# Rebalanced schedule around the first image's values, query maxima and outputs, and the second image's early scaling, exponentials and low parts, across the Scalar, Vector and Tensor engines

A Trainium2 kernel in raw Bass, reviewed for correctness before it was run.

## The reference

~~~python
import numpy as np
import jax
import jax.numpy as jnp
def _softmax(x, axis=-1):
    return jax.nn.softmax(x, axis=axis)
def _gelu(x):
    return jax.nn.gelu(x, approximate=True)
def _silu(x):
    return jax.nn.silu(x)
def _sigmoid(x):
    return jax.nn.sigmoid(x)
def _layernorm(x, axis=-1, eps=1e-05):
    m = jnp.mean(x, axis=axis, keepdims=True)
    v = jnp.var(x, axis=axis, keepdims=True)
    return (x - m) / jnp.sqrt(v + eps)
def _scatter_add(tgt, idx, src, axis=0):
    return tgt.at[idx].add(src)
def _segment_sum(src, seg, n):
    return jax.ops.segment_sum(src, seg, n)
kernel_name = 'mk_conv_seq_d2_conv_nhwc512_r2_66afb5'
def setup_inputs(seed: int=0):
    np.random.seed(seed)
    _w = jnp.asarray
    def _rec_inputs():
        import jax
        import jax.numpy as jnp
        _gk = jax.random.key(seed)
        x = -0.0002928 + 1 * jax.random.normal(jax.random.fold_in(_gk, 1), (2, 32, 32, 256), jnp.float32)
        return x
    x = _rec_inputs()
    def _L0_conv_setup():
        import jax, jax.numpy as jnp
        import numpy as np
        GROUPS = 32
        EPS = 1e-05
        def group_norm(x, gamma, beta):
            B, H, W, C = x.shape
            xg = x.reshape(B, H, W, GROUPS, C // GROUPS)
            mean = xg.mean(axis=(1, 2, 4), keepdims=True)
            var = xg.var(axis=(1, 2, 4), keepdims=True)
            xn = ((xg - mean) * jax.lax.rsqrt(var + EPS)).reshape(B, H, W, C)
            return xn * gamma + beta
        def conv1x1(x, w, b):
            return jnp.einsum('bhwc,cd->bhwd', x, w) + b
        key = jax.random.key(seed)
        ks = jax.random.split(key, 10)
        C = 256
        s = 1.0 / np.sqrt(C)
        inp = {'x': jax.random.normal(ks[0], (2, 32, 32, C), dtype=jnp.float32), 'gamma': jnp.ones((C,), jnp.float32), 'beta': jnp.zeros((C,), jnp.float32), 'wq': jax.random.normal(ks[1], (C, C), jnp.float32) * s, 'bq': jnp.zeros((C,), jnp.float32), 'wk': jax.random.normal(ks[2], (C, C), jnp.float32) * s, 'bk': jnp.zeros((C,), jnp.float32), 'wv': jax.random.normal(ks[3], (C, C), jnp.float32) * s, 'bv': jnp.zeros((C,), jnp.float32), 'wp': jax.random.normal(ks[4], (C, C), jnp.float32) * s, 'bp': jnp.zeros((C,), jnp.float32)}
        return inp
    _L0_conv_all = _L0_conv_setup()
    _L0_conv_in = {k: v for k, v in _L0_conv_all.items() if k in ('gamma', 'beta', 'wq', 'bq', 'wk', 'bk', 'wv', 'bv', 'wp', 'bp')}
    del _L0_conv_all
    def _L1_conv_setup():
        import jax, jax.numpy as jnp
        import numpy as np
        GROUPS = 32
        EPS = 1e-06
        key = jax.random.key(seed)
        ks = jax.random.split(key, 6)
        B, H, W, C = (4, 32, 32, 256)
        s = 1.0 / np.sqrt(C)
        return {'inputs': jax.random.normal(ks[0], (B, H, W, C), dtype=jnp.float32), 'gn_gamma': jnp.ones((C,), dtype=jnp.float32), 'gn_beta': jnp.zeros((C,), dtype=jnp.float32), 'wq': jax.random.normal(ks[1], (C, C), dtype=jnp.float32) * s, 'bq': jnp.zeros((C,), dtype=jnp.float32), 'wk': jax.random.normal(ks[2], (C, C), dtype=jnp.float32) * s, 'bk': jnp.zeros((C,), dtype=jnp.float32), 'wv': jax.random.normal(ks[3], (C, C), dtype=jnp.float32) * s, 'bv': jnp.zeros((C,), dtype=jnp.float32), 'wo': jax.random.normal(ks[4], (C, C), dtype=jnp.float32) * s, 'bo': jnp.zeros((C,), dtype=jnp.float32)}
    _L1_conv_all = _L1_conv_setup()
    _L1_conv_in = {k: v for k, v in _L1_conv_all.items() if k in ('gn_gamma', 'gn_beta', 'wq', 'bq', 'wk', 'bk', 'wv', 'bv', 'wo', 'bo')}
    del _L1_conv_all
    return {'x': x, 'L0_conv_gamma': _L0_conv_in['gamma'], 'L0_conv_beta': _L0_conv_in['beta'], 'L0_conv_wq': _L0_conv_in['wq'], 'L0_conv_bq': _L0_conv_in['bq'], 'L0_conv_wk': _L0_conv_in['wk'], 'L0_conv_bk': _L0_conv_in['bk'], 'L0_conv_wv': _L0_conv_in['wv'], 'L0_conv_bv': _L0_conv_in['bv'], 'L0_conv_wp': _L0_conv_in['wp'], 'L0_conv_bp': _L0_conv_in['bp'], 'L1_conv_gn_gamma': _L1_conv_in['gn_gamma'], 'L1_conv_gn_beta': _L1_conv_in['gn_beta'], 'L1_conv_wq': _L1_conv_in['wq'], 'L1_conv_bq': _L1_conv_in['bq'], 'L1_conv_wk': _L1_conv_in['wk'], 'L1_conv_bk': _L1_conv_in['bk'], 'L1_conv_wv': _L1_conv_in['wv'], 'L1_conv_bv': _L1_conv_in['bv'], 'L1_conv_wo': _L1_conv_in['wo'], 'L1_conv_bo': _L1_conv_in['bo']}
def reference(x, L0_conv_gamma, L0_conv_beta, L0_conv_wq, L0_conv_bq, L0_conv_wk, L0_conv_bk, L0_conv_wv, L0_conv_bv, L0_conv_wp, L0_conv_bp, L1_conv_gn_gamma, L1_conv_gn_beta, L1_conv_wq, L1_conv_bq, L1_conv_wk, L1_conv_bk, L1_conv_wv, L1_conv_bv, L1_conv_wo, L1_conv_bo):
    import jax
    import jax.numpy as jnp
    def _L0_conv_ref(x, gamma, beta, wq, bq, wk, bk, wv, bv, wp, bp):
        import jax, jax.numpy as jnp
        import numpy as np
        GROUPS = 32
        EPS = 1e-05
        def group_norm(x, gamma, beta):
            B, H, W, C = x.shape
            xg = x.reshape(B, H, W, GROUPS, C // GROUPS)
            mean = xg.mean(axis=(1, 2, 4), keepdims=True)
            var = xg.var(axis=(1, 2, 4), keepdims=True)
            xn = ((xg - mean) * jax.lax.rsqrt(var + EPS)).reshape(B, H, W, C)
            return xn * gamma + beta
        def conv1x1(x, w, b):
            return jnp.einsum('bhwc,cd->bhwd', x, w) + b
        B, H, W, C = x.shape
        N = H * W
        xn = group_norm(x, gamma, beta)
        q = conv1x1(xn, wq, bq).reshape(B, N, C)
        k = conv1x1(xn, wk, bk).reshape(B, N, C)
        v = conv1x1(xn, wv, bv).reshape(B, N, C)
        scale = 1.0 / jnp.sqrt(jnp.asarray(C, x.dtype))
        scores = jnp.einsum('bnc,bmc->bnm', q, k) * scale
        attn = jax.nn.softmax(scores, axis=-1)
        out = jnp.einsum('bnm,bmc->bnc', attn, v).reshape(B, H, W, C)
        return conv1x1(out, wp, bp) + x
    def _L1_conv_ref(inputs, gn_gamma, gn_beta, wq, bq, wk, bk, wv, bv, wo, bo):
        import jax, jax.numpy as jnp
        import numpy as np
        GROUPS = 32
        EPS = 1e-06
        B, H, W, C = inputs.shape
        xg = inputs.astype(jnp.float32).reshape(B, H, W, GROUPS, C // GROUPS)
        mean = jnp.mean(xg, axis=(1, 2, 4), keepdims=True)
        var = jnp.var(xg, axis=(1, 2, 4), keepdims=True)
        xg = (xg - mean) * jax.lax.rsqrt(var + EPS)
        x = xg.reshape(B, H, W, C) * gn_gamma + gn_beta
        q = jnp.einsum('bhwc,cd->bhwd', x, wq) + bq
        k = jnp.einsum('bhwc,cd->bhwd', x, wk) + bk
        v = jnp.einsum('bhwc,cd->bhwd', x, wv) + bv
        N = H * W
        q = q.reshape(B, N, C) * (1.0 / jnp.sqrt(jnp.float32(C)))
        k = k.reshape(B, N, C)
        v = v.reshape(B, N, C)
        scores = jnp.einsum('bnc,bmc->bnm', q, k)
        attn = jax.nn.softmax(scores.astype(jnp.float32), axis=-1).astype(q.dtype)
        out = jnp.einsum('bmc,bnm->bnc', v, attn)
        out = out.reshape(B, H, W, C)
        out = jnp.einsum('bhwc,cd->bhwd', out, wo) + bo
        return out + inputs
    def _gn(v, G=32, eps=1e-05):
        B_, H_, W_, C_ = v.shape
        g = v.reshape(B_, H_, W_, G, C_ // G)
        m = jnp.mean(g, axis=(1, 2, 4), keepdims=True)
        s = jnp.var(g, axis=(1, 2, 4), keepdims=True)
        return ((g - m) / jnp.sqrt(s + eps)).reshape(v.shape)
    def _ln_c(v, eps=1e-06):
        m = jnp.mean(v, axis=-1, keepdims=True)
        s = jnp.var(v, axis=-1, keepdims=True)
        return (v - m) / jnp.sqrt(s + eps)
    def _ln_t(v, eps=1e-05):
        m = jnp.mean(v, axis=-1, keepdims=True)
        s = jnp.var(v, axis=-1, keepdims=True)
        return (v - m) / jnp.sqrt(s + eps)
    def _to_tokens(v):
        B_, H_, W_, C_ = v.shape
        return v.reshape(B_, H_ * W_, C_)
    def _from_tokens(t, like):
        return t.reshape(like.shape)
    x = _L0_conv_ref(x, L0_conv_gamma, L0_conv_beta, L0_conv_wq, L0_conv_bq, L0_conv_wk, L0_conv_bk, L0_conv_wv, L0_conv_bv, L0_conv_wp, L0_conv_bp)
    x = _L1_conv_ref(x, L1_conv_gn_gamma, L1_conv_gn_beta, L1_conv_wq, L1_conv_bq, L1_conv_wk, L1_conv_bk, L1_conv_wv, L1_conv_bv, L1_conv_wo, L1_conv_bo)
    return x
_drawn_inputs = setup_inputs
def setup_inputs(seed=0):
    import zlib
    import numpy as np
    out = dict(_drawn_inputs(seed))
    spreads = {'L0_conv_gamma': (1.0, 0.2),
     'L0_conv_beta': (0.0, 0.1),
     'L0_conv_bq': (0.0, 0.66),
     'L0_conv_bk': (0.0, 0.8),
     'L0_conv_bv': (0.0, 0.1),
     'L0_conv_bp': (0.0, 0.1),
     'L1_conv_gn_gamma': (1.0, 0.2),
     'L1_conv_gn_beta': (0.0, 0.1),
     'L1_conv_bq': (0.0, 0.8),
     'L1_conv_bk': (0.0, 0.8),
     'L1_conv_bv': (0.0, 0.1),
     'L1_conv_bo': (0.0, 0.1)}
    factors = {}
    for name, (base, spread) in spreads.items():
        noise = np.random.default_rng([zlib.crc32(name.encode()), seed]).standard_normal(out[name].shape)
        drawn = base * np.exp(spread * noise) if base else spread * noise
        out[name] = jnp.asarray(drawn.astype(out[name].dtype))
    for name, factor in factors.items():
        out[name] = (out[name] * factor).astype(out[name].dtype)
    return out
~~~

## The kernel before

This version passed the check below.

Parts that the change does not touch are left out, as marked.

~~~python
from contextlib import ExitStack
import concourse.bass as bass
from concourse import mybir
F32 = mybir.dt.float32
F32R = mybir.dt.float32r
ALU = mybir.AluOpType
ACT = mybir.ActivationFunctionType
AX_X = mybir.AxisListType.X
P = 128
GROUPS = 32
EPS = (1e-5, 1e-6)
BANK = 512
VECTORS = ("gamma", "beta", "bv", "bq", "bk", "bp")
WIDE = VECTORS[3:6]
def two_attention_layers(nc, x, layers, vectors, out):
    IMAGES, N, C = x.shape
    LAYERS = len(layers)
    UNITS = IMAGES * LAYERS
    KC = C // P
    NB = N // P
    HALVES = N // BANK
    CHUNKS = UNITS * HALVES
    QB = BANK // P
    SQ = 32
    BLOCKS = BANK // SQ
    QUARTERS = P // SQ
    BY_PE = 1
    BY_KEYS = 5
    W_COPIES = 2 * QUARTERS
    PER_GROUP = C // GROUPS
    WX = C + 2
    VX = 2 * C + 2
    SCALE = C ** -0.5
    NV = len(VECTORS)
    NR = NB // 2
    TQ = KC * HALVES
    RING = 7
    TILES = 12
    MOVED = 16 * QUARTERS * KC
    P_TILES = 16
    assert C == 256 and N == 1024 and IMAGES == 2 and LAYERS == 2
    x_rows = x.rearrange("b (k p) c -> b p k c", k=NB)
    vectors_of_layer = vectors.rearrange("(a l v) c -> a l v c", a=1, v=NV)
# ... lines 44 to 69 left out
    between = nc.dram_tensor("between", [IMAGES, N, C], F32, kind="Internal").ap()
    with ExitStack() as ctx:
        def sb(name, shape, dt=F32, stack=ctx):
            return stack.enter_context(nc.sbuf_tensor(name, shape, dt))
        def ps(name):
            return ctx.enter_context(nc.psum_tensor(name, [P, BANK], F32))
        def sem(name):
            return ctx.enter_context(nc.semaphore(name))
# ... lines 78 to 97 left out
        V = [sb(f"V{i}", [P, NB, VX], F32R) for i in range(2)]
        w_row = sb("w_row", [P, NB])
        R = sb("R", [P, BANK])
# ... lines 101 to 106 left out
        S = sb("S", [P, TILES, BANK])
# ... lines 108 to 139 left out
        X = ps("X")
# ... lines 141 to 213 left out
        def wait_for_x_low(engine, v, quarters):
            if v < IMAGES:
                engine.wait_ge(dv_xl, v * TQ + quarters)
            else:
                engine.wait_ge(po_xl, (v - IMAGES) * TQ + quarters)
        block = ctx.enter_context(nc.Block())
        @block.sync
# ... lines 221 to 266 left out
        def _(pool):
# ... lines 268 to 324 left out
            def x_low(v, q):
                h, k = divmod(q, KC)
                cols = slice(h * BANK, (h + 1) * BANK)
                pool.wait_ge(ac_xh, v * TQ + q + 1)
                nc.gpsimd.tensor_tensor(xn_lo[:, k, cols], xraw[:, k, cols], xn_hi[:, k, cols].bitcast(F32),
                                        ALU.subtract).then_inc(po_xl, 1)
# ... lines 331 to 335 left out
            power(0)
            pool.wait_ge(dv_xl, TQ)
            weighted_rows(0)
            weighted_rows(1)
            pool.wait_ge(dv_ob, 1)
            for u in range(UNITS):
# ... lines 342 to 348 left out
                if 0 < u < UNITS - 1:
                    power(u + 1)
                    for q in range(TQ):
                        x_low(u + 1, q)
                for kb in range(NB):
                    p_low(2 * u + 1, kb)
        @block.scalar
        def _(act):
# ... lines 357 to 372 left out
            def Wx_high(l, k):
                bank = X[:, k * C:(k + 1) * C]
                act.wait_ge(pe_Wx, KC * (l + 1))
                nc.scalar.copy(Wx_hi[:, l, k, 0:C], bank).then_inc(ac_Wx, 1)
            def normalise(v, q):
                h, k = divmod(q, KC)
                act.wait_ge(dv_stat, stat(v, SHIFT, SHIFT_D))
                cols = slice(h * BANK, (h + 1) * BANK)
                nc.scalar.activation(xraw[:, k, cols], xraw[:, k, cols], ACT.Identity, bias=shift[:, k:k + 1],
                                     scale=gain[:, k:k + 1]).then_inc(ac_xn, 1)
            def xn_high(v, q):
                h, k = divmod(q, KC)
                cols = slice(h * BANK, (h + 1) * BANK)
                if v:
                    act.wait_ge(pe_S, v * 2 * NB)
                    act.wait_ge(ac_xn, (v - 1) * TQ + q + 1)
                    nc.scalar.copy(xn_hi[:, k, cols], xraw[:, k, cols]).then_inc(ac_xh, 1)
                else:
                    act.wait_ge(dv_stat, SHIFT)
                    nc.scalar.activation(xn_hi[:, k, cols], xraw[:, k, cols], ACT.Identity, bias=shift[:, k:k + 1],
                                         scale=gain[:, k:k + 1]).then_inc(ac_xh, 1)
            weight_transposed(0, 0)
            weight_transposed(0, 1)
            raw_rows(0)
            A_high(0, 0)
            for r in range(1, NR):
                raw_rows(r)
            A_high(0, 1)
            weight_transposed(0, 2)
            weight_transposed(1, 0)
            weight_transposed(1, 1)
            xn_high(0, 0)
            xn_high(0, 1)
            for k in range(KC):
                Wx_high(0, k)
            xn_high(0, 2)
            xn_high(0, 3)
            A_high(1, 0)
            def t_high(u, h, k):
                act.wait_ge(pe_t, u * TQ + h * KC + k + 1)
                if u == 0:
                    act.wait_ge(dv_att, k + 1)
                nc.scalar.activation(t_hi[:, k, h * BANK:(h + 1) * BANK], bank_of("t", u, h, k)[:], ACT.Identity,
                                     bias=att[:, u // IMAGES, U0 + k:U0 + k + 1]).then_inc(ac_t, 1)
            def v_high(u, m):
                if u >= 2:
                    act.wait_ge(pe_O, 2 * (u - 1) * QB)
                act.wait_ge(pe_V, u * NB + m + 1)
                nc.scalar.copy(V[u % 2][:, m, 0:C], bank_of("V", u, m)[:, 0:C]).then_inc(ac_V, 1)
            def score_copy(c, kb):
                if c * NB + kb >= TILES:
                    act.wait_ge(po_P, c * NB + kb - TILES + 1)
                act.wait_ge(pe_S, c * NB + kb + 1)
                nc.scalar.copy(S[:, tile_of(c, kb), :], bank_of("S", c, kb)[:]).then_inc(ac_S, 1)
            def exponentials(c, kb):
                if c > 1:
                    act.wait_ge(pe_O, (c - 1) * QB)
                act.wait_ge(dv_D, c * NB + kb + 1)
                tile = tile_of(c, kb)
                nc.scalar.activation(P_hi[:, exp_of(c, kb), :], S[:, tile, :], ACT.Exp)
                nc.scalar.activation(S[:, tile, :], S[:, tile, :], ACT.Exp).then_inc(ac_P, 1)
            t_high(0, 0, 0)
            t_high(0, 0, 1)
            weight_transposed(1, 2)
            A_high(1, 1)
            for k in range(KC):
                t_high(0, 1, k)
            for k in range(KC):
                Wx_high(1, k)
            for kb in range(NB):
                score_copy(0, kb)
            for m in range(NB):
                v_high(0, m)
            for kb in range(NB):
                score_copy(1, kb)
                if kb:
                    exponentials(0, kb - 1)
            exponentials(0, NB - 1)
            for q in range(TQ):
                normalise(1, q)
                if q:
                    xn_high(1, q - 1)
                if q == 2:
                    exponentials(1, 0)
            xn_high(1, TQ - 1)
            for kb in range(1, 6):
                if kb == 5:
                    t_high(1, 0, 0)
                exponentials(1, kb)
            t_high(1, 0, 1)
            for u in range(1, UNITS):
                before, first, second = 2 * u - 1, 2 * u, 2 * u + 1
                more = u < UNITS - 1
                for m in range(0 if u == 1 else 4, NB):
                    v_high(u, m)
                    if m == 5 or u == 1 and m == 2:
                        exponentials(before, 6 + m // 3)
                for kb in range(NB):
                    score_copy(first, kb)
                for kb in range(NB):
                    if kb in (2, 3):
                        t_high(u, 1, kb - 2)
                    exponentials(first, kb)
                for kb in range(NB):
                    score_copy(second, kb)
                if more:
                    for q in range(TQ):
                        normalise(u + 1, q)
                        if q:
                            xn_high(u + 1, q - 1)
                    xn_high(u + 1, TQ - 1)
                for kb in range(6):
                    if more and kb in (1, 2):
                        t_high(u + 1, 0, kb - 1)
                    exponentials(second, kb)
                    if more and kb >= 3:
                        v_high(u + 1, kb - 3)
                if more:
                    exponentials(second, 6)
                    v_high(u + 1, 3)
            for kb in range(6, NB):
                exponentials(CHUNKS - 1, kb)
        @block.vector
        def _(dve):
            nc.vector.memset(R[:, 0:P], 1.0).then_inc(dv_ones, 1)
            nc.vector.memset(minus_half[:], -0.5)
            nc.vector.memset(mv_turn[:], 0.0)
            nc.vector.memset(ones[:].bitcast(F32), 1.0)
            for v in V:
                nc.vector.memset(v[:, :, C:C + 2].bitcast(F32), 1.0)
            for l in range(LAYERS):
                nc.vector.memset(eps[:, l:l + 1], EPS[l])
                for wx in (Wx_hi, Wx_lo):
                    last = nc.vector.memset(wx[:, l, :, C + 1:WX].bitcast(F32), 0.0)
            last.then_inc(dv_const, 1)
            dve.wait_ge(dv_const, 1)
            def statistics_of(v, r):
                if v == 0:
                    dve.wait_ge(pe_xT, r + 1)
                    for k in range(KC):
                        last = nc.vector.bn_stats(bn[:, k, r, :], rows_bank(r)[:, 2 * k * P:2 * (k + 1) * P])
                    last.then_inc(dv_bn, 1)
                    return
                else:
                    wait_for_x_low(dve, v - 1, TQ)
                    dve.wait_ge(mv_x[v, 0 if v == 1 or r == 1 else r], MOVED)
                    nc.vector.transpose(xraw[:, :, 2 * r * P:2 * (r + 1) * P],
                                        moved[:, :, 2 * r:2 * r + 2].rearrange("p k i g c -> p k (i g c)")
                                        ).then_inc(dv_turn, 1)
                    dve.wait_ge(dv_turn, (v - 1) * NR + r + 1)
                for k in range(KC):
                    last = nc.vector.bn_stats(bn[:, k, r, :], xraw[:, k, 2 * r * P:2 * (r + 1) * P])
                last.then_inc(dv_bn, 1)
            def A_low(l, k):
                bank = ring[4 * l + k]
                dve.wait_ge(ac_A, KC * l + k + 1)
                nc.vector.scalar_tensor_tensor(A_lo[:, l, k, :], bank[:, 0:C], SCALE,
                                               A_hi[:, l, k, :].bitcast(F32), ALU.mult, ALU.subtract)
                nc.vector.scalar_tensor_tensor(Wx_lo[:, l, k, C:C + 1], bank[:, C:C + 1], SCALE,
                                               Wx_hi[:, l, k, C:C + 1].bitcast(F32), ALU.mult, ALU.subtract
                                               ).then_inc(dv_A, 1)
            def Wx_low(l, k):
                bank = X[:, k * C:(k + 1) * C]
                dve.wait_ge(ac_Wx, KC * (l + 1))
                nc.vector.tensor_tensor(Wx_lo[:, l, k, 0:C], bank, Wx_hi[:, l, k, 0:C].bitcast(F32), ALU.subtract
                                        ).then_inc(dv_Wx, 1)
            def attention_vector(l, n):
                bq, bk = (wide[:, l, WIDE.index(name), :] for name in ("bq", "bk"))
                dve.wait_ge(ld_wide[l], 16)
                nc.vector.tensor_tensor_reduce(out=products[:, l, n, :], in0=w_raw[l, "wk"][:, n, :] if n < KC else bk,
                                               in1=bq, scale=SCALE, scalar=0.0, op0=ALU.mult, op1=ALU.add,
                                               accum_out=att[:, l, n:n + 1]).then_inc(dv_att, 1)
            def output_biases():
                dve.wait_ge(pe_oa, 1)
                for l in range(LAYERS):
                    dve.wait_ge(ld_wide[l], 16)
                    last = nc.vector.tensor_tensor(out_bias[:, l, :], X[:, l * C:(l + 1) * C],
                                                   wide[:, l, WIDE.index("bp"), :], ALU.add)
                last.then_inc(dv_ob, 1)
            def channel_statistics(v):
                dve.wait_ge(dv_bn, v * NR + NR)
                for k in range(KC):
# ... lines 555 to 613 left out
            def normalise_first(q):
# ... lines 615 to 617 left out
                nc.vector.tensor_scalar(S[:, q, :], xraw[:, k, h * BANK:(h + 1) * BANK], gain[:, k:k + 1],
                                        shift[:, k:k + 1], ALU.mult, ALU.add).then_inc(dv_xn, 1)
            def xn_low(v, q):
                h, k = divmod(q, KC)
                cols = slice(h * BANK, (h + 1) * BANK)
                if v == 0:
                    dve.wait_ge(dv_xn, q + 1)
                dve.wait_ge(ac_xh, v * TQ + q + 1)
                normal = xraw[:, k, cols] if v else S[:, q, :]
                nc.vector.tensor_tensor(xn_lo[:, k, cols], normal, xn_hi[:, k, cols].bitcast(F32), ALU.subtract
# ... lines 628 to 641 left out
            for q in range(2):
                xn_low(0, q)
            for n in range(2):
                attention_vector(0, n)
            def t_low(u, h, k):
                dve.wait_ge(ac_t, u * TQ + h * KC + k + 1)
                cols = slice(h * BANK, (h + 1) * BANK)
                nc.vector.scalar_tensor_tensor(t_lo[:, k, cols], bank_of("t", u, h, k)[:],
# ... lines 650 to 658 left out
            def running_max(c, kb):
                dve.wait_ge(ac_S, c * NB + kb + 1)
                if kb > 1:
                    dve.wait_ge(dv_R, count_R(c, kb - 1))
                earlier = R[:] if kb > 1 else S[:, tile_of(c, 0), :]
                nc.vector.tensor_tensor(R[:], bank_of("S", c, kb)[:], earlier, ALU.max).then_inc(dv_R, 1)
            def query_maxima(c):
                dve.wait_ge(pe_R, c + 1)
                nc.vector.tensor_reduce(neg_max[:], X[:, :].rearrange("p (j n) -> p j n", j=QB), AX_X, ALU.max,
                                        negate=True).then_inc(dv_max, 1)
            def query_shift(c):
                dve.wait_ge(dv_V, c // 2 * NB + (c % 2 + 1) * QB)
                w = w_row[:, (c % 2) * QB:(c % 2 + 1) * QB]
                dve.wait_ge(dv_max, c + 1)
                nc.vector.tensor_tensor(neg_less[:], neg_max[:], w, ALU.subtract).then_inc(dv_shift, 1)
                dve.wait_ge(dv_shift, 2 * c + 1)
                nc.vector.tensor_tensor(neg_shift[:], neg_less[:], w, ALU.add).then_inc(dv_shift, 1)
            def maxima_to_all(c, meanwhile=lambda: None):
                half, quarter, n = 2 * SQ, SQ, c - BY_PE
                dve.wait_ge(dv_R, count_R(c, NB - 1))
                nc.vector.transpose(X[:], R[:]).then_inc(dv_fold, 1)
                dve.wait_ge(dv_fold, 7 * n + 1)
                nc.vector.tensor_reduce(folded[:, 0, :], X[:, :].rearrange("p (b n) -> p b n", n=SQ), AX_X, ALU.max,
                                        negate=True).then_inc(dv_fold, 1)
                dve.wait_ge(dv_fold, 7 * n + 2)
                meanwhile()
                at = [X[:, BLOCKS * m:BLOCKS * (m + 1)] for m in range(4)]
                nc.vector.tensor_copy(at[0][0:half], folded[half:P, 0, :]).then_inc(dv_fold, 1)
                dve.wait_ge(dv_fold, 7 * n + 3)
                nc.vector.tensor_tensor(folded[0:half, 1, :], at[0][0:half], folded[0:half, 0, :], ALU.min
                                        ).then_inc(dv_fold, 1)
                dve.wait_ge(dv_fold, 7 * n + 4)
                nc.vector.tensor_copy(at[1][0:quarter], folded[quarter:half, 1, :])
                nc.vector.tensor_copy(at[1][quarter:half], folded[0:quarter, 1, :]).then_inc(dv_fold, 1)
                dve.wait_ge(dv_fold, 7 * n + 5)
                nc.vector.tensor_tensor(at[2][0:half], at[1][0:half], folded[0:half, 1, :], ALU.min
                                        ).then_inc(dv_fold, 1)
                w = w_query[:, c % 2, :]
                dve.wait_ge(po_w, (c // 2 + 1) * W_COPIES)
                dve.wait_ge(dv_fold, 7 * n + 6)
                nc.vector.tensor_tensor(at[3][0:half], at[2][0:half], w, ALU.subtract).then_inc(dv_fold, 1)
                dve.wait_ge(dv_fold, 7 * n + 7)
                nc.vector.tensor_tensor(spread[0:half, :], at[3][0:half], w, ALU.add)
                nc.vector.tensor_tensor(spread[half:P, :], at[3][0:half], w, ALU.add).then_inc(dv_X, 1)
                dve.wait_ge(dv_X, 2 * n + 1)
                nc.vector.transpose(X[:], spread[:, :, None].to_broadcast([P, BLOCKS, SQ])).then_inc(dv_X, 1)
            def shifted(c, kb):
                if c < BY_PE:
                    dve.wait_ge(pe_M, c + 1)
                else:
                    dve.wait_ge(dv_X, 2 * (c - BY_PE) + 2)
                tile = S[:, tile_of(c, kb), :]
                nc.vector.tensor_tensor(tile, X[:], tile, ALU.add).then_inc(dv_D, 1)
            def output(c, j):
                n, bank = c * QB + j, bank_of("O", c, j)
                inv = row_inv[:, n % 2:n % 2 + 1]
                dve.wait_ge(pe_O, n + 1)
                nc.vector.reciprocal(inv, bank[:, C:C + 1]).then_inc(dv_inv, 1)
                dve.wait_ge(po_resid, n + 1)
                dve.wait_ge(dv_inv, n + 1)
                rows = xnat[:, (c // 2) % IMAGES, (c % 2) * QB + j, :]
                nc.vector.scalar_tensor_tensor(rows, bank[:, 0:C], inv, rows, ALU.mult, ALU.add).then_inc(dv_O, 1)
            for q in range(2, TQ):
                normalise_first(q)
                xn_low(0, q)
            for k in range(KC):
                Wx_low(0, k)
            for k in range(KC):
                t_low(0, 0, k)
            for k in range(KC):
                A_low(1, k)
            attention_vector(0, 2)
            for k in range(KC):
                t_low(0, 1, k)
            for k in range(KC):
                Wx_low(1, k)
            statistics_of(1, 0)
            for kb in range(1, NB):
                running_max(0, kb)
                if kb < NR:
                    statistics_of(1, kb)
                if kb == NR:
                    channel_statistics(1)
                if kb == NR + 1:
                    output_biases()
            for m in range(QB):
                v_low(0, m)
            query_maxima(0)
            query_shift(0)
            turn_statistics(1)
            for m in range(QB, NB):
                v_low(0, m)
                if m == QB:
                    turned_deviation(1)
                if m == QB + 1:
                    turned_variance(1)
                if m < NB - 1:
                    attention_vector(1, m - QB)
            shifted(0, 0)
            affine_map(1)
            shifted(0, 1)
            for kb in range(1, NB):
                running_max(1, kb)
                if kb < NB - 1:
                    shifted(0, kb + 1)
            maxima_to_all(1)
            for kb in range(2):
                shifted(1, kb)
            for q in range(2):
                xn_low(1, q)
            for kb in range(2, 4):
                shifted(1, kb)
            for q in range(2, TQ):
                xn_low(1, q)
            for kb in range(4, NB):
                shifted(1, kb)
            for j in range(QB):
                output(0, j)
                if j in (1, 3):
                    t_low(1, 0, j // 2)
            for u in range(1, UNITS):
                before, first, second = 2 * u - 1, 2 * u, 2 * u + 1
                more = u < UNITS - 1
                for m in range(NB):
                    v_low(u, m)
                    if u > 1 and m == 4:
                        shifted(before, 7)
                for kb in range(1, NB):
                    running_max(first, kb)
                    if more and kb in (4, 7):
                        statistics_of(u + 1, kb // 3 - 1)
                maxima_to_all(first)
                output(before, 0)
                for kb in range(4):
                    shifted(first, kb)
                output(before, 1)
                t_low(u, 1, 0)
                shifted(first, 4)
                t_low(u, 1, 1)
                shifted(first, 5)
                shifted(first, 6)
                shifted(first, 7)
                output(before, 2)
                output(before, 3)
                def statistics_again():
                    if more:
                        affine_map(u + 1)
                for kb in range(1, 5):
                    running_max(second, kb)
                if more:
                    statistics_of(u + 1, 2)
                running_max(second, 5)
                running_max(second, 6)
                if more:
                    statistics_of(u + 1, 3)
                    channel_statistics(u + 1)
                    turn_statistics(u + 1)
                running_max(second, 7)
                if more:
                    turned_deviation(u + 1)
                    turned_variance(u + 1)
                maxima_to_all(second, statistics_again)
                output(first, 0)
                shifted(second, 0)
                shifted(second, 1)
                if not more:
                    shifted(second, 2)
                    shifted(second, 3)
                output(first, 1)
                if more:
                    shifted(second, 2)
                    shifted(second, 3)
                    output(first, 2)
                    shifted(second, 4)
                    output(first, 3)
                    t_low(u + 1, 0, 0)
                    shifted(second, 5)
                    t_low(u + 1, 0, 1)
                    shifted(second, 6)
                else:
                    for kb in range(4, NB):
                        shifted(second, kb)
                    output(first, 2)
                    output(first, 3)
            for j in range(QB):
                output(CHUNKS - 1, j)
        @block.tensor
        def _(pe):
            def transpose_weight(l, n):
                name, bank = (("wq", ring[4]), ("wk", ring[5]), ("wv", ring[RING - 1] if l else X))[n]
                pe.wait_ge(ld_w[l, name], 16)
                if l and name == "wv":
                    pe.wait_ge(dv_stat, VARE)
                elif l:
                    pe.wait_ge(ac_wT, n + 1)
                elif name == "wv":
                    pe.wait_ge(dv_vec, 1)
                for kd in range(KC):
                    for kc in range(KC):
                        last = nc.tensor.transpose(bank[:, kd * C + kc * P:kd * C + (kc + 1) * P],
                                                   w_raw[l, name][:, kc, kd * P:(kd + 1) * P], ident[:])
                last.then_inc(pe_wT, 1)
            def A_product(l, mc):
                bank = ring[4 * l + mc]
                pe.wait_ge(ac_wT, 3 * l + 2)
                pe.wait_ge(po_bk, l + 1)
                for kd in range(KC):
                    last = nc.tensor.matmul(bank[:, 0:C + 1], wqT[:, l, kd, mc * P:(mc + 1) * P],
                                            wkT_bk[:, l, kd, :], start=(kd == 0), stop=(kd == KC - 1))
                last.then_inc(pe_A, 1)
            def Wx_product(l, mc):
                pe.wait_ge(ac_wT, 3 * l + 3)
                pe.wait_ge(ld_w[l, "wp"], 16)
# ... lines 872 to 891 left out
            def wait_for_bank(*tile):
# ... lines 893 to 900 left out
                if kind == "t":
                    pe.wait_ge(dv_t, at[0] * TQ + at[1] * KC + at[2] + 1)
                elif kind == "V":
                    pe.wait_ge(dv_V, at[0] * NB + at[1] + 1)
# ... lines 905 to 970 left out
                bank = bank_of("t", u, h, k)
                cols = slice(h * BANK, (h + 1) * BANK)
                mine = slice(k * P, (k + 1) * P)
                for kc in range(KC):
                    if k == 0:
                        wait_for_x_low(pe, u, h * KC + kc + 1)
                    nc.tensor.matmul(bank[:], A_lo[:, l, kc, mine], xn_hi[:, kc, cols], start=(kc == 0), stop=False)
                    nc.tensor.matmul(bank[:], A_hi[:, l, kc, mine], xn_lo[:, kc, cols], start=False, stop=False)
                    last = nc.tensor.matmul(bank[:], A_hi[:, l, kc, mine], xn_hi[:, kc, cols],
                                            start=False, stop=(kc == KC - 1))
                last.then_inc(pe_t, 1)
            def values(u, m):
                l = u // IMAGES
                wait_for_bank("V", u, m)
                wait_for_x_low(pe, u, (m // QB + 1) * KC)
                bank = bank_of("V", u, m)[:, 0:WX]
                rows = slice(m * P, (m + 1) * P)
                for kc in range(KC):
                    nc.tensor.matmul(bank, xn_lo[:, kc, rows], Wx_hi[:, l, kc, :], start=(kc == 0), stop=False)
                    nc.tensor.matmul(bank, xn_hi[:, kc, rows], Wx_lo[:, l, kc, :], start=False, stop=False)
                    last = nc.tensor.matmul(bank, xn_hi[:, kc, rows], Wx_hi[:, l, kc, :],
                                            start=False, stop=(kc == KC - 1))
                last.then_inc(pe_V, 1)
            def scores(c, kb):
                u, h = divmod(c, 2)
                pe.wait_ge(dv_t, u * TQ + (h + 1) * KC)
                wait_for_bank("S", c, kb)
                bank = bank_of("S", c, kb)
                keys = slice(kb * P, (kb + 1) * P)
                cols = slice(h * BANK, (h + 1) * BANK)
                for kc in range(KC):
                    nc.tensor.matmul(bank[:], xn_lo[:, kc, keys], t_hi[:, kc, cols], start=(kc == 0), stop=False)
                    nc.tensor.matmul(bank[:], xn_hi[:, kc, keys], t_lo[:, kc, cols], start=False, stop=False)
                    last = nc.tensor.matmul(bank[:], xn_hi[:, kc, keys], t_hi[:, kc, cols],
                                            start=False, stop=(kc == KC - 1))
                last.then_inc(pe_S, 1)
            def maxima_by_query(c):
                pe.wait_ge(dv_R, count_R(c, NB - 1))
                if c:
                    pe.wait_ge(dv_D, c * NB)
                else:
                    pe.wait_ge(dv_ob, 1)
                for j in range(QB):
                    last = nc.tensor.transpose(X[:, j * P:(j + 1) * P], R[:, j * P:(j + 1) * P], ident[:])
                last.then_inc(pe_R, 1)
            def shift_to_all(c):
                pe.wait_ge(dv_shift, 2 * c + 2)
                for j in range(QB):
                    last = nc.tensor.transpose(X[:, j * P:(j + 1) * P], neg_shift[:, j:j + 1].to_broadcast([P, P]),
                                               ident[:])
                last.then_inc(pe_M, 1)
            def attend(c, j, kb):
                v, tile, mine = V[(c // 2) % 2], exp_of(c, kb), slice(j * P, (j + 1) * P)
                bank = bank_of("O", c, j)
                nc.tensor.matmul(bank[:, 0:C + 2], P_hi[:, tile, mine], v[:, kb, 0:C + 2], start=(kb == 0), stop=False)
                nc.tensor.matmul(bank[:, 0:C], P_hi[:, tile, mine], v[:, kb, C + 2:VX], start=False, stop=False)
                last = nc.tensor.matmul(bank[:, 0:C + 2], P_lo[:, tile, mine], v[:, kb, 0:C + 2],
                                        start=False, stop=(kb == NB - 1))
                if kb == NB - 1:
                    last.then_inc(pe_O, 1)
            def attention(c, behind):
                pe.wait_ge(po_P, (c + 1) * NB)
                for j in range(QB):
                    wait_for_bank("O", c, j)
                    for kb in range(NB):
                        attend(c, j, kb)
                    if j in behind:
                        behind[j]()
            def attention_by_keys(c, kb):
                pe.wait_ge(po_P, c * NB + kb + 1)
                for j in range(QB):
                    if kb == 0:
                        wait_for_bank("O", c, j)
                    attend(c, j, kb)
            first_t_product(0)
            A_product(1, 1)
            first_t_product(1)
            for mc in range(KC):
                Wx_product(1, mc)
            for kb in range(NB):
                if kb == 5:
                    output_biases_to_all()
                scores(0, kb)
            for m in range(NB):
                values(0, m)
                if m == 4:
                    maxima_by_query(0)
            shift_to_all(0)
            for kb in range(NB):
                scores(1, kb)
            for kb in range(NB):
                attention_by_keys(0, kb)
            for k in range(KC):
                t_product(1, 0, k)
            for u in range(1, UNITS):
                before, first, second = 2 * u - 1, 2 * u, 2 * u + 1
                more = u < UNITS - 1
                def second_half():
                    for k in range(KC):
                        t_product(u, 1, k)
                def next_first_half():
                    if more:
                        for k in range(KC):
                            t_product(u + 1, 0, k)
                for m in range(NB):
                    values(u, m)
                for kb in range(NB):
                    scores(first, kb)
                attention(before, {1: second_half})
                for kb in range(NB):
                    scores(second, kb)
                attention(first, {3: next_first_half})
            for kb in range(BY_KEYS):
                attention_by_keys(CHUNKS - 1, kb)
            pe.wait_ge(po_P, CHUNKS * NB)
            for j in range(QB):
                for kb in range(BY_KEYS, NB):
                    attend(CHUNKS - 1, j, kb)
_L0 = {"gamma": "L0_conv_gamma", "beta": "L0_conv_beta", "wq": "L0_conv_wq", "bq": "L0_conv_bq", "wk": "L0_conv_wk",
       "bk": "L0_conv_bk", "wv": "L0_conv_wv", "bv": "L0_conv_bv", "wp": "L0_conv_wp", "bp": "L0_conv_bp"}
_L1 = {"gamma": "L1_conv_gn_gamma", "beta": "L1_conv_gn_beta", "wq": "L1_conv_wq", "bq": "L1_conv_bq",
       "wk": "L1_conv_wk", "bk": "L1_conv_bk", "wv": "L1_conv_wv", "bv": "L1_conv_bv", "wp": "L1_conv_wo",
       "bp": "L1_conv_bo"}
def kernel(**inputs):
    import numpy as _np
    import concourse.bacc as _bacc
    from concourse import mybir as _mybir
    from concourse.bass_utils import run_bass_kernel_spmd as _run
    nc = _bacc.Bacc("TRN2", target_bir_lowering=False, num_devices=1)
    arrays = {}
    def dram(name, a):
        a = _np.ascontiguousarray(a)
        arrays[f"in_{name}"] = a
        return nc.dram_tensor(f"in_{name}", a.shape, _mybir.dt.from_np(a.dtype), kind="ExternalInput").ap()
    x = dram("x", inputs["x"])
    layers = [{k: dram(names[k], inputs[names[k]]) for k in ("wq", "wk", "wv", "wp")} for names in (_L0, _L1)]
    vectors = dram("vectors", _np.stack([inputs[names[k]] for names in (_L0, _L1) for k in VECTORS]))
    out = nc.dram_tensor("out_0", inputs["x"].shape, _mybir.dt.float32, kind="ExternalOutput").ap()
    two_attention_layers(nc, x.rearrange("b h w c -> b (h w) c"), layers, vectors,
                         out.rearrange("b h w c -> b (h w) c"))
    r = _run(nc, [arrays], core_ids=[0])
    return r.results[0]["out_0"]
~~~

## The change

The change retimes the hand-off from the first attention unit to the second. The query maxima of chunk 0 are taken and spread earlier, between the `values(0, m)` products. The first chunk's outputs and `t_low(1, 0, k)` come forward on the Vector engine, ahead of the last shifted scores of chunk 1. Those scores and their exponentials move in among the `v_low(1, m)` and `v_high(1, m)` steps, so that the Tensor engine gets its banks and the `t` operand sooner.

~~~diff
--- before.py
+++ after.py
@@ -454,20 +454,22 @@
                     xn_high(1, q - 1)
                 if q == 2:
                     exponentials(1, 0)
             xn_high(1, TQ - 1)
-            for kb in range(1, 6):
-                if kb == 5:
+            for kb in range(1, 5):
+                if kb == 4:
                     t_high(1, 0, 0)
                 exponentials(1, kb)
             t_high(1, 0, 1)
             for u in range(1, UNITS):
                 before, first, second = 2 * u - 1, 2 * u, 2 * u + 1
                 more = u < UNITS - 1
                 for m in range(0 if u == 1 else 4, NB):
                     v_high(u, m)
-                    if m == 5 or u == 1 and m == 2:
-                        exponentials(before, 6 + m // 3)
+                    if u == 1 and m in (1, 4, 7):
+                        exponentials(before, 5 + m // 3)
+                    if u > 1 and m == 5:
+                        exponentials(before, 7)
                 for kb in range(NB):
                     score_copy(first, kb)
                 for kb in range(NB):
                     if kb in (2, 3):
@@ -742,9 +744,10 @@
                 if kb == NR + 1:
                     output_biases()
             for m in range(QB):
                 v_low(0, m)
-            query_maxima(0)
+                if m == 1:
+                    query_maxima(0)
             query_shift(0)
             turn_statistics(1)
             for m in range(QB, NB):
                 v_low(0, m)
@@ -765,25 +768,26 @@
             for kb in range(2):
                 shifted(1, kb)
             for q in range(2):
                 xn_low(1, q)
-            for kb in range(2, 4):
+            for kb in range(2, 5):
                 shifted(1, kb)
-            for q in range(2, TQ):
-                xn_low(1, q)
-            for kb in range(4, NB):
-                shifted(1, kb)
-            for j in range(QB):
-                output(0, j)
-                if j in (1, 3):
-                    t_low(1, 0, j // 2)
+            output(0, 0)
+            output(0, 1)
+            shifted(1, 5)
+            output(0, 2)
+            output(0, 3)
+            for k in range(KC):
+                t_low(1, 0, k)
             for u in range(1, UNITS):
                 before, first, second = 2 * u - 1, 2 * u, 2 * u + 1
                 more = u < UNITS - 1
                 for m in range(NB):
                     v_low(u, m)
                     if u > 1 and m == 4:
                         shifted(before, 7)
+                    if u == 1 and m in (2, 5):
+                        shifted(before, 6 + m // 4)
                 for kb in range(1, NB):
                     running_max(first, kb)
                     if more and kb in (4, 7):
                         statistics_of(u + 1, kb // 3 - 1)
@@ -1052,11 +1056,12 @@
                     output_biases_to_all()
                 scores(0, kb)
             for m in range(NB):
                 values(0, m)
-                if m == 4:
+                if m == 2:
                     maxima_by_query(0)
-            shift_to_all(0)
+                if m == 6:
+                    shift_to_all(0)
             for kb in range(NB):
                 scores(1, kb)
             for kb in range(NB):
                 attention_by_keys(0, kb)
~~~

## The check

The check is the build for the chip, then a run in the instruction-level simulator with its race detector on. The run must end, and the outputs must be finite and agree with the reference within bounds. The ways it can end:

A. it passes
B. a data race: two accesses to the same memory (SBUF, PSUM or DRAM) that nothing orders, a PSUM bank conflict among them
C. a semaphore race: a wait that different increments can meet, or an increment or clear that is not ordered with a wait and can change what the wait sees
D. deadlock or hang: instructions wait on each other for ever, whether the build finds the cycle, the simulator stops, or the run times out
E. NaN or inf turns up in an output or on the way
F. wrong values: finite, but they differ from the reference by more than the check allows
G. a read of memory that was never written or still holds another tile's data, or an access out of bounds
H. the build refuses the kernel: no space, an operand or instruction that the hardware rules do not allow, or a check of the builder such as low-precision accumulation
I. the chip stops the program with an error

## The review, before the run

**Least trusted place: the low parts of the second image (`xn_lo`, semaphore `dv_xl`).** `TQ = KC * HALVES` is 4, so each image has four quarters. The wait for units 0 and 1 is `engine.wait_ge(dv_xl, v * TQ + quarters)`, which needs up to 8 for v = 1.

The old Vector stream called `xn_low` eight times:
- (0,0) and (0,1) early, then (0,2) and (0,3) beside `normalise_first`;
- (1,0) and (1,1);
- (1,2) and (1,3) from `for q in range(2, TQ): xn_low(1, q)`.

The change deletes that last loop. No added line calls `xn_low` again. The new block goes from `shifted(1, 4)` to `output(0, 0)`, `output(0, 1)`, `shifted(1, 5)`, `output(0, 2)`, `output(0, 3)`, `t_low`. The addition inside the `u` loop is only `shifted(before, 6 + m // 4)`.

Pool does not make up for it. Its visible call is `x_low(u + 1, q)` under `0 < u < UNITS - 1`, so it serves units 2 and 3, and it increments `po_xl`. The left-out lines are unchanged, and the old counts already closed at 8. `dv_xl` therefore stops at 4 + 2 = 6.

**Who waits for more than 6.**
- `t_product(1, 0, k)` needs 4 + 2 = 6 and runs.
- `values(1, 0..3)` need `(m // QB + 1) * KC` = 2, so 6, and run.
- `values(1, 4)` needs 4 + 4 = 8 and never starts.
- Scalar stops at `v_high(1, 4)`, which waits for `pe_V` = 13.
- Vector passes `shifted(1, 6)` and stops at `v_low(1, 4)`, for want of the high part.
- Pool waits for exponentials 6 and 7 of chunk 1, which sit behind `v_high(1, 4)`.
- Vector's later `statistics_of(2, 0)` also asks for `wait_for_x_low(dve, 1, TQ)`, which is 8, on its own counter.

Nothing can release these waits. The stale second half of `xn_lo` is not read, because the Tensor engine is held first. The failure is therefore a hang and not wrong values.

**Could something else fail before that?**
- `X` bank: `maxima_by_query(0)` still waits for the last `dv_R` and for `dv_ob`. `query_maxima(0)` waits for `pe_R`. `shift_to_all(0)` waits for `dv_shift` = 2, which follows the Vector read of `X`. `shifted(0, 0)` waits for `pe_M`. Safe.
- Earlier maxima: Vector needs values 0 and 1 before `query_maxima(0)`, and the Tensor engine has issued 0 to 2 by then. `query_shift(0)` needs `dv_V` = 4, and `shift_to_all(0)` follows values 0 to 6. There is no cycle.
- `R`: `running_max(1, 1)` follows `query_maxima(0)`, hence follows the transposes that read `R`. Safe.
- Exponentials of chunk 1: old order 0..7, new order 0, 1..4, then 5, 6, 7 from `5 + m // 3` at m = 1, 4, 7. Each occurs once and in order. For u > 1, `exponentials(before, 7)` is what the old expression gave.
- Shifted scores of chunk 1: 0..4, 5, then 6 and 7 from `6 + m // 4` at m = 2, 5. The `dv_D` count stays in order, ahead of chunk 2.
- `t_high(1, 0, 0)` now follows exponential 3, which needs `dv_D` = 12, reached before `output(0, 0)`. `t_low` follows both. Safe.
- `output(0, j)` waits for `pe_O`, which depends on chunk 0's exponentials and not on the moved `shifted(1, 5)`. `row_inv` keeps its alternation.
- The order of the S, V, O and t products on the Tensor engine is unchanged, so the ring's bank assignment still holds.
- No shape, dtype, operand form or arithmetic changes.

Chances: A 2%, B 2%, C 1%, D 92%, E 0.5%, F 1%, G 1%, H 0.5%, I 0%.
Forecast: D.

## The result

The version deadlocked.

~~~text
DeadlockException: Deadlock detected!
simulate(): machine quiescent with 45 timeline(s) still parked — deadlock:
  core 0 I-1515: parked on SemWait { wait: SyncWait { sync_type: semaphore, id: 169, ant_name: Some("ac_V"), wait_mode: sem_ge_imm, wait_value: Some(13), wait_reg: None }, receive_overhead_ns: 7 }
  core 0 I-1516: parked on DeviceAcquire { device: Engine { engine: DVE, component: WAIT_STAGE }, role: OTHER, parts: DeviceParts { mask: 65535, mode: 0 } }
  core 0 I-1518: parked on DeviceAcquire { device: Engine { engine: DVE, component: WAIT_STAGE }, role: OTHER, parts: DeviceParts { mask: 65535, mode: 0 } }
  core 0 I-1519: parked on DeviceAcquire { device: Engine { engine: DVE, component: WAIT_STAGE }, role: OTHER, parts: DeviceParts { mask: 65535, mode: 0 } }
  core 0 I-1521: parked on DeviceAcquire { device: Engine { engine: DVE, component: WAIT_STAGE }, role: OTHER, parts: DeviceParts { mask: 65535, mode: 0 } }
  core 0 I-1523: parked on DeviceAcquire { device: Engine { engine: DVE, component: WAIT_STAGE }, role: OTHER, parts: DeviceParts { mask: 65535, mode: 0 } }
  core 0 I-1524: parked on DeviceAcquire { device: Engine { engine: DVE, component: WAIT_STAGE }, role: OTHER, parts: DeviceParts { mask: 65535, mode: 0 } }
  core 0 I-1526: parked on DeviceAcquire { device: Engine { engine: DVE, component: WAIT_STAGE }, role: OTHER, parts: DeviceParts { mask: 65535, mode: 0 } }
  core 0 I-1527: parked on DeviceAcquire { device: Engine { engine: DVE, component: WAIT_STAGE }, role: OTHER, parts: DeviceParts { mask: 65535, mode: 0 } }
  core 0 I-2705: parked on DeviceAcquire { device: Engine { engine: PE, component: WAIT_STAGE }, role: OTHER, parts: DeviceParts { mask: 65535, mode: 0 } }
  core 0 I-2705: parked on SemWait { wait: SyncWait { sync_type: semaphore, id: 183, ant_name: Some("dv_xl"), wait_mode: sem_ge_imm, wait_value: Some(8), wait_reg: None }, receive_overhead_ns: 29 }
  core 0 I-2706: parked on DeviceAcquire { device: Engine { engine: PE, component: WAIT_STAGE }, role: OTHER, parts: DeviceParts { mask: 65535, mode: 0 } }
  core 0 I-2707: parked on DeviceAcquire { device: Engine { engine: PE, component: WAIT_STAGE }, role: OTHER, parts: DeviceParts { mask: 65535, mode: 0 } }
  core 0 I-2708: parked on DeviceAcquire { device: Engine { engine: PE, component: WAIT_STAGE }, role: OTHER, parts: DeviceParts { mask: 65535, mode: 0 } }
  core 0 I-2709: parked on DeviceAcquire { device: Engine { engine: PE, component: WAIT_STAGE }, role: OTHER, parts: DeviceParts { mask: 65535, mode: 0 } }
[cut]
~~~

## The repair

A later version passed the same check. Against the failing version:

~~~diff
--- before.py
+++ after.py
@@ -763,27 +763,30 @@
             for kb in range(1, NB):
                 running_max(1, kb)
                 if kb < NB - 1:
                     shifted(0, kb + 1)
             maxima_to_all(1)
             for kb in range(2):
                 shifted(1, kb)
             for q in range(2):
                 xn_low(1, q)
-            for kb in range(2, 5):
+            for kb in range(2, 4):
                 shifted(1, kb)
+            for q in range(2, TQ):
+                xn_low(1, q)
             output(0, 0)
             output(0, 1)
-            shifted(1, 5)
+            shifted(1, 4)
             output(0, 2)
             output(0, 3)
-            for k in range(KC):
-                t_low(1, 0, k)
+            t_low(1, 0, 0)
+            shifted(1, 5)
+            t_low(1, 0, 1)
             for u in range(1, UNITS):
                 before, first, second = 2 * u - 1, 2 * u, 2 * u + 1
                 more = u < UNITS - 1
                 for m in range(NB):
                     v_low(u, m)
                     if u > 1 and m == 4:
                         shifted(before, 7)
                     if u == 1 and m in (2, 5):
                         shifted(before, 6 + m // 4)
~~~

## Why

**The fault.** The change removes the only Vector-engine lines that make the second half of the second image's low parts:

`for q in range(2, TQ):` / `xn_low(1, q)`

No added line calls `xn_low` in their place. With `TQ = KC * HALVES` = 4, the calls left are four for image 0 and two for image 1, from `for q in range(2):` / `xn_low(1, q)`. At one `dv_xl` increment per call, the counter ends at 6. The increment itself falls in left-out lines. That count rests on the old version closing at 8 and on the tool's unmet wait.

**The waiters in code order.**
- Tensor: `t_product(1, 0, k)` needs at most `dv_xl` = 1·4 + 2 = 6. `values(1, 0)` to `values(1, 3)` need 4 + 2 = 6. `values(1, 4)` calls `wait_for_x_low(pe, u, (m // QB + 1) * KC)`, which is 4 + 4 = 8. This is the first Tensor wait for 8 in code order, and the tool shows a Tensor instruction parked on `dv_xl` with `wait_value: Some(8)`.
- Scalar: `v_high` adds one to `ac_V` per call. The thirteenth call is `v_high(1, 4)`, which waits for `pe_V` = 8 + 4 + 1 = 13, the increment of `values(1, 4)`.
- Vector: in the `u = 1` trip, after `shifted(1, 6)` and `v_low(1, 3)`, comes `v_low(1, 4)`. Its body is left out. The parked wait on `ac_V` for 13 fits it.

So Vector waits for Scalar, Scalar for Tensor, and Tensor for two Vector instructions that are not in the program. After `v_low(1, 4)` the printed Vector stream holds no `xn_low` call. This is a missing increment, and not two existing instructions in the wrong order. The shown lines parked on `WAIT_STAGE` name the same two engines, Vector and Tensor, and fit instructions queued behind the two waits.

**The repair.** The cure is the restored pair `for q in range(2, TQ):` / `xn_low(1, q)`, placed after `shifted(1, 3)` and before `output(0, 0)`. It brings `dv_xl` to 8, so `values(1, 4)` can start.

It is a real cure and does not silence the check: the restored calls write the two quarters of `xn_lo` for image 1 that had been lost. Lowering the wait to 6 would have let the Tensor engine read image 0's low parts there.

The pair can run at that place. `xn_low(1, q)` waits for `ac_xh`, up to 8. Scalar issues all four `xn_high(1, q)` needing only `exponentials(1, 0)` among chunk 1's exponentials, whose `shifted(1, 0)` is earlier on Vector.

The other repair lines move `shifted(1, 4)`, `shifted(1, 5)` and `t_low(1, 0, 1)`. By the visible waits they have nothing to do with the hang. `exponentials(1, 4)` needs `shifted(1, 4)`, and `t_high(1, 0, 1)` follows that exponential on Scalar. In both versions `t_low(1, 0, 1)` comes after `shifted(1, 4)` on Vector. Putting back the two `xn_low` calls alone should suffice (not run).

The repaired version keeps the earlier `query_maxima(0)`, `maxima_by_query(0)` and `shift_to_all(0)`, and the new spread of exponentials, and it passes. Those parts are therefore not the cause.

**Not settled.** The tool output is cut, so the parked Scalar and Pool instructions are not seen. Why the loop was dropped, and whether the moved `shifted` lines save time, are also not shown.

## On a chip

It should hang on a chip too: the printed code holds no instruction that could raise `dv_xl` from 6 to 8, so the wait does not depend on simulator timing. The Trainium skill's page "Debugging Trainium Hangs" lists an unsatisfiable set of semaphore waits among the usual causes of kernel-level hangs and describes how such a run ends in an execution timeout. No run on a chip is shown.

## The review in hindsight

The review named both the cause and the letter. The deciding step was to list every `xn_low` call before and after the change and to set the total, 4 + 2 = 6, against the largest wait, `v * TQ + quarters` = 8. It then excluded Pool as a second source, since `x_low(u + 1, q)` serves units 2 and 3 and raises `po_xl`.

It went on to find the first waiter, `values(1, 4)`, and the places where Scalar and Vector would stop. The tool's two shown semaphore waits, `dv_xl` for 8 and `ac_V` for 13, are the ones that chain gives. Its statement about Pool could not be checked against the cut output.

## What to carry to other kernels

When a schedule edit replaces a block of calls with a reordered one, list the calls removed and the calls added, with their arguments, and account for each before judging the new order. Here the missing calls were `xn_low(1, 2)` and `xn_low(1, 3)`. Then, for each semaphore those calls raise, compare the total of increments with the largest value any engine waits for. The wait that fails may sit on another engine and well after the edit, as the Tensor engine's wait in `values(1, 4)` did.
